# A change to a kernel

A Trainium2 kernel in raw Bass. Each change is traced through the code before it is run; then its result is given, and at the end why.

## The inputs

From the reference program:

~~~python
kernel_name = 'mk_hybrid_d1_jaxref_r8_8713a9'
~~~

The reference program's inputs, by name, type and shape:

~~~text
L0_attn_a_x: float32 [8, 256, 128]
L0_attn_a_Wq: float32 [128, 128]
L0_attn_a_bq: float32 [128]
L0_attn_a_Wk: float32 [128, 128]
L0_attn_a_bk: float32 [128]
L0_attn_a_Wv: float32 [128, 128]
L0_attn_a_bv: float32 [128]
L0_attn_a_Wo: float32 [128, 128]
L0_attn_a_bo: float32 [128]
L0_attn_b_W_K: float32 [16, 64, 128]
L0_attn_b_W_Q: float32 [16, 64, 128]
L0_attn_b_W_V: float32 [16, 64, 128]
L0_attn_b_W_O: float32 [128, 1024]
L0_ffn_centroids: float32 [8, 128]
L0_ffn_ln_g: float32 [8, 128]
L0_ffn_ln_b: float32 [8, 128]
L0_ffn_w1: float32 [8, 512, 128]
L0_ffn_b1: float32 [8, 512]
L0_ffn_w2: float32 [8, 128, 512]
L0_ffn_b2: float32 [8, 128]
~~~

## The kernel

This version passes the check below. Parts that the changes do not touch are left out, as marked.

~~~python
from contextlib import ExitStack
import concourse.bass as bass
from concourse import mybir
F32 = mybir.dt.float32
BF16 = mybir.dt.bfloat16
I32 = mybir.dt.int32
ALU = mybir.AluOpType
ACT = mybir.ActivationFunctionType
AX = mybir.AxisListType
P = 128
NB = 8
L = 256
T = L // P
NT = NB * T
D = 128
EPS = 1e-5
HA = 16
# ... lines 18 to 34 left out
RELOAD = ((0, 1), (1, 4), (4, 6), (6, 8))
RING = 4
BLOCKS = 3
MASKED = -1e30
NE = 8
# ... lines 40 to 50 stand in the diff
XS_AT = WR * WP + XR * ROW + 2 * F
# ... lines 52 to 63 stand in the diff
    r = np.arange(P)
    c[:, C_ID:C_ID + P] = np.eye(P)
    c[:, C_BEFORE:C_BEFORE + P] = r[:, None] < r[None]
    c[:, C_CAUSAL:C_CAUSAL + P] = np.where(r[None] > r[:, None], MASKED, 0.0)
# ... lines 68 to 80 stand in the diff
    r = np.arange(P)
    to = np.zeros((P, 2, 2 * HA), np.float32)
# ... lines 83 to 88 left out
def view(tile, offset, dims, rows=P):
    step = tile[:].ap[0][0]
    return bass.AP(tile, offset, [[step, rows]] + [list(d) for d in dims])
class Own:
    def __init__(self, eng, sem, per):
        self.eng, self.sem, self.per, self.n = eng, sem, per, 0
# ... lines 95 to 97 left out
    def after(self, ins):
        self.n += 1
        assert self.n <= self.per
        ins.then_inc(self.sem, 1)
        self.eng.wait_ge(self.sem, self.base + self.n)
def need(eng, sem, n):
    if not isinstance(n, int) or n > 0:
        eng.wait_ge(sem, n)
def hybrid_layer(nc, x_in, w_a, wo_a, b_a, bo_a, w_b, wo_b, cent, w1, w2, b2, sel_in, const, out):
    ctx = ExitStack()
    with ctx:
        def sb(name, shape, dt=F32):
            return ctx.enter_context(nc.sbuf_tensor(name, shape, dt))
# ... lines 111 to 114 left out
        ps = ctx.enter_context(nc.psum_tensor("ps", [P, 8 * 512], F32))
        wide = ps
        bank = [ps[:, (5 + i) * 512:(6 + i) * 512] for i in range(3)]
        cst = sb("cst", [P, C_COLS])
        ident = cst[:, C_ID:C_ID + P]
# ... lines 120 to 143 left out
        wps = sb("wps", [P, NE * WP])
        wring = [pv[:, i * WP:(i + 1) * WP] for i in range(WR)]
        w2s = sb("w2s", [P, NE * FC * D])
# ... lines 147 to 153 stand in the diff
        rr = sb("rr", [P, 2 * NT])
        rv = sb("rv", [P, NT])
        var2 = sb("var2", [P, NT])
# ... lines 157 to 169 left out
        hsum = sb("hsum", [P, NG * NE], BF16)
        row_f = sb("row_f", [P, NT])
        row = sb("row", [P, NT], I32)
        over = sb("over", [P, NE * JMAX])
        total_s = sb("total_s", [P, NE])
# ... lines 175 to 192 stand in the diff
        ys = [pv[:, XS_AT + (2 + i) * P:XS_AT + (3 + i) * P] for i in range(YR)]
        dest = [sb(f"dest{i}", [P, 1], I32) for i in range(YR)]
        xs_dram = nc.dram_tensor("sorted_in", (NE * NTOK, ROW), F32, kind="Internal").ap()
        x_dram = nc.dram_tensor("after_ffn", (NTOK, D), F32, kind="Internal").ap()
# ... lines 197 to 207 left out
        (a_ve, a_rs, a_xn, a_xT, a_xTs, a_proj, a_qkv, a_p, a_s, a_lm, a_e, a_w, a_ex, a_pv, a_sum, a_y,
         a_x, a_vs, a_df, a_z) = sems("a_", "ve rs xn xT xTs proj qkv p s lm e w ex pv sum y x vs df z")
        in_f, in_b, in_r, filled, in_back = sems("", "in_f in_b in_r filled in_back")
        (n_ve, n_rs) = sems("n_", "ve rs")
        (f_ve, f_rs, f_cf, f_vh, f_res, f_vT, f_vTs, f_aff, f_oh, f_am, f_ea, f_al, f_rank, f_row, f_hs, f_total,
         f_tab, f_sent, f_tx, f_xs, f_h, f_ha, f_hv, f_y, f_ys) = sems(
            "f_", "ve rs cf vh res vT vTs aff oh am ea al rank row hs total tab sent tx xs h ha hv y ys")
        f_ld, f_wl = [sem(f"f_ld{i}") for i in range(XR)], [sem(f"f_wl{i}") for i in range(WR)]
        f_st = [sem(f"f_st{i}") for i in range(YR)]
        (b_w, b_xn, b_xT, b_xTs, b_j, b_qk, b_vp, b_v, b_s, b_mx, b_e, b_r, b_n, b_t, b_pa, b_pd, b_pv,
# ... lines 218 to 241 stand in the diff
            return n[0] * STEPS + n[1]
        def ok(n):
# ... lines 244 to 247 left out
        def group_at(n):
            return divmod(nth(n) - 2 * STEPS - 1, 2 * STEPS)
# ... lines 250 to 272 left out
        def _(sp):
            xv = x_in.rearrange("b (t p) d -> t p b d", p=P)
            xr = xres[:].rearrange("p (n d) -> p n d", d=D)
            def load_x(i):
                sp.dma_start(xr[:, 4 * i:4 * i + 4, :], xv[i // 2][:, i % 2 * 4:i % 2 * 4 + 4, :]).then_inc(in_x[i], 16)
            load_x(0)
            sp.dma_start(cst[:], const).then_inc(in_c, 16)
            load_x(1)
            sp.dma_start(wa[:], w_a).then_inc(in_a, 16)
            sp.dma_start(ba[:], b_a).then_inc(in_a, 16)
            load_x(2)
            load_x(3)
            sp.dma_start(bo_r[:], bo_a).then_inc(in_a, 16)
            sp.dma_start(sel[:], sel_in).then_inc(in_a, 16)
            sp.dma_start(woa[:], wo_a).then_inc(in_a, 16)
            for dst, src in ((cent_s, cent), (wps, w1), (w2s, w2)):
                sp.dma_start(dst[:], src).then_inc(in_f, 16)
            sp.dma_start(b2s[:], bass.AP(b2.tensor, 0, [[0, P], [1, NE * D]])).then_inc(in_f, 16)
            for dst, src in ((wb, w_b), (wob, wo_b)):
                sp.dma_start(dst[:], src).then_inc(in_b, 16)
# ... lines 293 to 328 stand in the diff
            nc.gpsimd.memset(view(kT, 0, [[W_A, NB], [1, P]]), 0.0)
            nc.gpsimd.memset(view(vT, 0, [[W_A, NB], [1, P]]), 0.0)
            nc.gpsimd.memset(zero[:], 0.0)
            nc.gpsimd.memset(ones_bf[:], 1.0).then_inc(zeroed, 1)
# ... lines 333 to 338 left out
            def add_up(r):
# ... lines 340 to 347 left out
                nc.gpsimd.tensor_tensor(view(sum2, r % RP * 4 * P, [[2 * P, 2], [1, 2 * P]]),
                                        view(sum4, 0, [[4 * P, 2], [1, 2 * P]]),
                                        view(sum4, 2 * P, [[4 * P, 2], [1, 2 * P]]), ALU.add).then_inc(a_sum, 1)
# ... lines 351 to 357 left out
            def dispatch(k, g, tiles=range(GT)):
                n = k * NG + g + 1
                pool.wait_ge(f_row, n)
                pool.wait_ge(f_vh, n)
                pool.wait_ge(f_res, n)
                pool.wait_ge(f_al, n)
                for i in tiles:
                    t = g * GT + i
# ... lines 366 to 374 stand in the diff
            pool.wait_ge(filled, 16)
            for g in range(NG):
# ... lines 377 to 384 stand in the diff
                nc.gpsimd.tensor_tensor(view(rstd, lo, [[NB, T], [1, n]]), view(veps, lo, [[NB, T], [1, n]]),
                                        view(mhalf, 0, [[n, T], [1, n]]), ALU.pow).then_inc(n_rs, 1)
# ... lines 387 to 395 left out
            def step(b, j):
# ... lines 397 to 399 left out
                    powers_b(j + 1)
# ... lines 401 to 420 stand in the diff
                act.wait_ge(a_xT, u + 1)
                need(act, a_proj, 3 * (u - 1))
                nc.scalar.copy(xnT[:, u % 2 * UL:(u % 2 + 1) * UL], bank[0]).then_inc(a_xTs, 1)
            def projected(u, i):
# ... lines 425 to 429 left out
                nc.scalar.activation(dst, view(wide, (6, 7, 4)[i] * 512, [[P, 4], [1, P]]), ACT.Identity,
                                     bias=ba[:, i:i + 1]).then_inc(a_qkv, 1)
# ... lines 432 to 437 left out
            def exps_a(t):
                act.wait_ge(a_lm, t + 1)
                e, n = t * SLOTS * P, rest(t) * P
                nc.scalar.activation(ex[:, e + n:e + n + P], smax[:, t * P:(t + 1) * P], ACT.Exp, scale=-ISCALE_A)
# ... lines 442 to 448 stand in the diff
            for u in range(NU):
# ... lines 450 to 457 left out
            def residual(k, g):
                n = k * NG + g + 1
                act.wait_ge(f_cf, n)
                for t in range(g * GT, (g + 1) * GT):
                    x = place_of(k, t) * D
                    last = nc.scalar.activation(pack[:, t * ROW + D:t * ROW + 2 * D], xres[:, x:x + D],
                                                ACT.Identity, bias=shift[:, t:t + 1], scale=plus[:, t:t + 1])
                last.then_inc(f_res, 1)
            def turned_v(k, g):
                n = k * NG + g
                act.wait_ge(f_vT, n + 1)
                need(act, f_aff, n)
                nc.scalar.copy(vTt[:], bank[k][:]).then_inc(f_vTs, 1)
            def exps(k, g):
# ... lines 472 to 504 stand in the diff
                    turned_v(0, g)
                if g > 0:
                    exps(0, g - 1)
            act.wait_ge(in_f, 4 * 16)
            ffn(0)
            def exp_b(n, x):
                act.wait_ge(b_mx, 2 * nth(n) + x + 1)
                for hh in range(2):
                    for t in range(T):
                        o, m = p_at(n, x, hh, t), m_at(n, x) + t * 2 + hh
                        c = (2 * x + hh) * 512 + t * P
                        last = nc.scalar.activation(pb[:, o:o + (t + 1) * P], wide[:, c:c + (t + 1) * P], ACT.Exp,
                                                    bias=nmax[:, m:m + 1], scale=-1.0, accum_out=psum[:, m:m + 1])
                last.then_inc(b_e, 1)
            def copy_p(n, x, hh):
# ... lines 520 to 522 left out
                nc.scalar.copy(pT[:, c:c + BLOCKS * P], bank[hh][:, 0:BLOCKS * P]).then_inc(b_pa, 1)
            def copy_v(n, i):
                act.wait_ge(b_vp, nth(n) + 3)
                c = (i % 2 * HB + i // 2 * 8) * DHB
                nc.scalar.copy(vb[:, c:c + 8 * DHB], bank[2][:]).then_inc(b_v, 1)
# ... lines 528 to 536 stand in the diff
                    copy_p(n, 1, 1)
                if some(bv) and j != 1 or some(b) and j == 1:
# ... lines 539 to 555 stand in the diff
            def turn_xn(u):
# ... lines 557 to 582 left out
            def total(t):
# ... lines 584 to 650 left out
            def turn_v(k, g):
                pe.wait_ge(f_vh, k * NG + g + 1)
                need(pe, f_vTs, k * NG + g)
                for i in range(GT):
                    t = g * GT + i
                    last = nc.tensor.transpose(bank[k][:, i * P:(i + 1) * P], pack[:, t * ROW:t * ROW + D], ident)
                last.then_inc(f_vT, 1)
            def affinity(k, g):
                pe.wait_ge(f_vTs, k * NG + g + 1)
                for i in range(GT):
                    c = aff_at[k][g] + i * NE
                    last = nc.tensor.matmul(wide[:, c:c + NE], vTt[:, i * P:(i + 1) * P], cent_s[:], start=True, stop=True)
                last.then_inc(f_aff, 1)
            def rank(k, g):
# ... lines 665 to 668 left out
                to, at = wide, rank_at[k][g]
                nc.tensor.matmul(to[:, at:at + GT * NE], before[:], onehot[:, c:c + GT * NE], start=True,
                                 stop=False, skip_group_check=True)
                for i in range(GT - 1):
# ... lines 673 to 731 stand in the diff
            for g in range(NG + 1):
# ... lines 733 to 781 left out
            def turn_p(n, x):
                pe.wait_ge(b_n, 2 * nth(n) + x + 1)
                for hh in (1, 0):
# ... lines 785 to 793 left out
                    else:
                        need(pe, b_pd, nth(n))
# ... lines 796 to 802 stand in the diff
                    for c in range(BLOCKS):
# ... lines 804 to 820 left out
            def step(b, j):
# ... lines 822 to 837 left out
                if 0 <= h < NG - 1 and d == 3:
                    pe.wait_ge(b_pa, 3 * nth(n) + 3)
                    turn_v(1, h)
# ... lines 841 to 862 stand in the diff
            def xtile(b, t):
                return xres[:, bass.ds((t * NB + b) * D, D)]
            def statistics(tiles, cols, done):
# ... lines 866 to 872 left out
                nc.vector.tensor_scalar(view(veps, lo, cols), view(mv, 2 * lo + 1, [[2 * d, n] for d, n in cols]), EPS,
                                        None, ALU.add).then_inc(done, 1)
# ... lines 875 to 994 left out
            def spread(g):
                lo = g * GT
                var = view(fmv, 2 * lo + 1, [[2, GT]])
                one, two = vv[:, 2 * lo:2 * lo + GT], vv[:, 2 * lo + GT:2 * lo + 2 * GT]
                fo.after(nc.vector.tensor_scalar(one, var, EPS, None, ALU.add))
                fo.after(nc.vector.reciprocal(rv[:, lo:lo + GT], one))
                fo.after(nc.vector.tensor_tensor(var2[:, lo:lo + GT], var, rv[:, lo:lo + GT], ALU.mult))
                nc.vector.tensor_scalar(two, var2[:, lo:lo + GT], EPS, None, ALU.add).then_inc(f_ve, 1)
# ... lines 1003 to 1018 left out
            def choose(k, g):
# ... lines 1020 to 1031 left out
            def count(k, g):
                lo = g * GT
                own = slice(lo, lo + GT)
                dve.wait_ge(f_oh, k * NG + g + 1)
                with nc.allow_low_precision(reason="counts of at most GT, exact in bfloat16"):
                    nc.vector.tensor_reduce(hsum[:, g * NE:(g + 1) * NE], view(onehot, lo * NE, [[1, NE], [NE, GT]]),
                                            AX.X, ALU.add).then_inc(f_hs, 1)
                fo.after(nc.vector.scalar_tensor_tensor(arg[:, own], amax[:, own], -1.0, root2[:, own],
                                                        ALU.mult, ALU.mult))
                nc.vector.tensor_scalar(arg[:, own], arg[:, own], 80.0, None, ALU.min).then_inc(f_am, 1)
            def place(k, g):
                lo = g * GT
                own = slice(lo, lo + GT)
                dve.wait_ge(f_rank, k * NG + g + 1)
                fo.after(nc.vector.tensor_tensor(experts_of(pick, lo, GT), view(wide, rank_at[k][g], [[NE, GT], [1, NE]]),
                                                 experts_of(onehot, lo, GT), ALU.mult))
                fo.after(nc.vector.tensor_reduce(row_f[:, own], experts_of(pick, lo, GT), AX.X, ALU.add))
                nc.vector.tensor_copy(row[:, own], row_f[:, own]).then_inc(f_row, 1)
# ... lines 1050 to 1126 stand in the diff
                means(0, g)
                spread(g)
            for g in range(NG + 2):
# ... lines 1130 to 1134 left out
                if 0 <= g - 1 < NG:
                    choose(0, g - 1)
# ... lines 1137 to 1142 stand in the diff
            nc.vector.tensor_scalar(wb[:, 0:HB * DHB], wb[:, 0:HB * DHB], float(DHB) ** -0.5, None,
                                    ALU.mult).then_inc(b_w, 1)
            def statistics_b(q):
                lo, hi = RELOAD[q]
# ... lines 1147 to 1188 left out
            def step(b, j):
# ... lines 1190 to 1223 left out
                if 0 <= h < NG - 1:
# ... lines 1225 to 1227 left out
                    if d == 1:
                        spread(h)
                    if d == 2:
# ... lines 1231 to 1239 stand in the diff
            dve.wait_ge(f_sent, NT * 16)
            nc.vector.tensor_copy(view(pack, 2 * D + 1, [[GT * ROW, NG], [2 * ROW, T], [ROW, 2]]),
                                  view(cst, C_TOKEN, [[2, NG], [NB, T], [1, 2]]))
# ... lines 1243 to 1254 stand in the diff
    import concourse.bacc as bacc
    from concourse.bass_utils import run_bass_kernel_spmd as run
# ... lines 1257 to 1282 left out
~~~

## The check

Each version is built for the chip and then run in the instruction-level simulator with its race detector on. The run must end, and the outputs must be finite and agree with the reference within bounds. A version can fail by a data race, a semaphore race, a deadlock, NaN or inf, wrong values, a read of memory that it has not written, or a refusal by the build. The simulator fills memory that was never written with NaN and refuses most reads of bytes that still belong to an earlier tile.

## Change 1, to the kernel above

~~~diff
--- before.py
+++ after.py
@@ -40,11 +40,18 @@
 F = 512
 FC = F // P
 NTOK = NB * L
-NSLOT = (NTOK + NE * (P - 1)) // P
-NDYN = NSLOT - NE
-JMAX = NTOK // P - 1
 GT = 4
 NG = NT // GT
+PASS = ((0, 1, 2, 3), (0, 1, 2), (3,))
+PTOK = tuple(len(g) * GT * P for g in PASS)
+NSLOT = tuple((n + NE * (P - 1)) // P for n in PTOK)
+NDYN = tuple(n - NE for n in NSLOT)
+S0 = (0, NSLOT[0], NSLOT[0] + NSLOT[1], sum(NSLOT))
+D0 = (0, NDYN[0], NDYN[0] + NDYN[1])
+START = (0, 0, PTOK[1])
+RUN = ((S0[0], S0[1]), (S0[1], S0[3]))
+NDMAX = max(NDYN)
+JMAX = NTOK // P - 1
 ROW = 2 * D + 2
 WP = F + FC + 2
 XR, WR, YR = 8, 4, 4
@@ -52,12 +59,12 @@
 SKIP = 4096.0
 C_ID, C_BEFORE, C_OPEN, C_CAUSAL, C_FIRST, C_UPTO = 0, 128, 256, 384, 512, 520
 C_SLOT = C_UPTO + NE * NE
-C_NEXT = C_SLOT + NDYN
-C_FULL = C_NEXT + NDYN
+C_NEXT = C_SLOT + NDMAX
+C_FULL = C_NEXT + NDMAX
 C_TOKEN = C_FULL + JMAX
 C_PART = C_TOKEN + NT
 C_REGION = C_PART + 1
-C_COLS = C_REGION + GT * NE
+C_COLS = C_REGION + 2 * GT * NE
 def constants():
     import numpy as np
     c = np.zeros((P, C_COLS), np.float32)
@@ -68,13 +75,14 @@
     c[:, C_FIRST:C_FIRST + NE] = NE - np.arange(NE)
     e = np.arange(NE)
     c[:, C_UPTO:C_UPTO + NE * NE] = (e[None] <= e[:, None]).astype(np.float32).reshape(-1)
-    c[:, C_SLOT:C_SLOT + NDYN] = np.arange(NDYN)
-    c[:, C_NEXT:C_NEXT + NDYN] = P * (1 + np.arange(NDYN))
+    c[:, C_SLOT:C_SLOT + NDMAX] = np.arange(NDMAX)
+    c[:, C_NEXT:C_NEXT + NDMAX] = P * (1 + np.arange(NDMAX))
     c[:, C_FULL:C_FULL + JMAX] = P * (1 + np.arange(JMAX))
     n = np.arange(NT)
     c[:, C_TOKEN:C_TOKEN + NT] = r[:, None] + P * (n // NB) + L * (n % NB)
     c[:, C_PART] = r
     c[:, C_REGION:C_REGION + GT * NE] = np.tile(NTOK * e, GT)
+    c[:, C_REGION + GT * NE:C_COLS] = np.tile(NTOK * e + START[2], GT)
     return c
 def selections():
     import numpy as np
@@ -147,7 +155,7 @@
         b2s = sb("b2s", [P, NE * D])
         before = sb("before", [P, P], BF16)
         ones_bf = sb("ones_bf", [P, P], BF16)
-        region = sb("region", [1, GT * NE], BF16)
+        region = sb("region", [1, 2 * GT * NE], BF16)
         zero = sb("zero", [P, 8 * ROW])
         fmv = sb("fmv", [P, NT * 2])
         vv = sb("vv", [P, 2 * NT])
@@ -175,18 +183,18 @@
         extra = sb("extra", [P, NE])
         upto = sb("upto", [P, NE * NE])
         end = sb("end", [P, NE])
-        past = sb("past", [P, NDYN * NE])
-        owner_f = sb("owner_f", [P, NDYN])
-        own_w2 = sb("own_w2", [P, NDYN], I32)
-        own_wp = sb("own_wp", [P, NDYN], I32)
+        past = sb("past", [P, NDMAX * NE])
+        owner_f = sb("owner_f", [P, NDMAX])
+        own_w2 = sb("own_w2", [P, NDMAX], I32)
+        own_wp = sb("own_wp", [P, NDMAX], I32)
         step_r = sb("step_r", [P, NE])
         step_v = sb("step_v", [P, NE])
-        past2 = sb("past2", [P, NDYN * NE])
-        first_f = sb("first_f", [P, NDYN])
-        first_r = sb("first_r", [P, NDYN], I32)
-        past3 = sb("past3", [P, NDYN * NE])
-        valid = sb("valid", [P, NDYN])
-        skip = sb("skip", [P, NSLOT])
+        past2 = sb("past2", [P, NDMAX * NE])
+        first_f = sb("first_f", [P, NDMAX])
+        first_r = sb("first_r", [P, NDMAX], I32)
+        past3 = sb("past3", [P, NDMAX * NE])
+        valid = sb("valid", [P, NDMAX])
+        skip = sb("skip", [P, S0[3]])
         xs = [pv[:, WR * WP + i * ROW:WR * WP + (i + 1) * ROW] for i in range(XR)]
         xsT = [pv[:, XS_AT + i * P:XS_AT + (i + 1) * P] for i in range(2)]
         hT = [pv[:, WR * WP + XR * ROW + i * F:WR * WP + XR * ROW + (i + 1) * F] for i in range(2)]
@@ -218,24 +226,40 @@
          b_z, b_o, b_x) = sems("b_", "w xn xT xTs j qk vp v s mx e r n t pa pd pv z o x")
         own_ln, own_sm, own_sum, own_f = sems("own_", "ln sm sum f")
         block = ctx.enter_context(nc.Block())
-        def loaded(tile, engine, limit):
+        def loaded(tile, n, engine, limit):
             return nc.values_load_multi_w_load_instructions(
-                tile[0:1, :], engines=[engine], min_val=0, max_val=limit,
+                tile[0:1, 0:n], engines=[engine], min_val=0, max_val=limit,
                 skip_runtime_bounds_check_because="clamped on the chip to this range")[1]
-        def landed(k, s, ring, total=NSLOT):
-            return 16 * (k * ((total - 1 - s % ring) // ring + 1) + s // ring)
-        def wait_all(eng, sem_list, k, total):
+        def slot(m):
+            q = sum(m >= S0[i] for i in (1, 2))
+            return q, m - S0[q]
+        def dyn(m):
+            q, s = slot(m)
+            return D0[q] + s - NE
+        def landed(i, ring):
+            return 16 * (i // ring)
+        def wait_all(eng, sem_list, total):
+            n = len(sem_list)
             for i, sm in enumerate(sem_list):
-                eng.wait_ge(sm, landed(k + 1, i, len(sem_list), total))
-        def w1_of(s):
-            return (wps, s * WP) if s < NE else (wring[(s - NE) % WR], 0)
+                eng.wait_ge(sm, 16 * ((total - 1 - i) // n + 1))
+        def w1_of(m):
+            s = slot(m)[1]
+            return (wps, s * WP) if s < NE else (wring[dyn(m) % WR], 0)
+        def depth(m):
+            return 2 if slot(m)[0] == 0 else 1
         jb = wide[:, 4 * 512:5 * 512]
         wb_ = [wide[:, i * 512:(i + 1) * 512] for i in range(5)]
-        aff_at = ((2 * 512, 6 * 512, 2 * 512, 6 * 512), (5 * 512, 5 * 512, 5 * 512, 2 * 512))
-        rank_at = ((7 * 512, 3 * 512, 7 * 512, 3 * 512), (5 * 512, 5 * 512, 5 * 512, 3 * 512))
-        total_at = 0
-        turned_ps = (bank[0], wb_[2])
-        hid_act, hid_dve = (bank[1], wb_[3]), (bank[2], wb_[4])
+        aff_at = ((2 * 512, 6 * 512, 2 * 512, 6 * 512), 4 * (5 * 512,))
+        rank_at = ((7 * 512, 3 * 512, 7 * 512, 3 * 512), 4 * (5 * 512,))
+        total_at = (0, 5 * 512 + 64, 5 * 512 + 64)
+        def turned_ps(m):
+            return (bank[0], wb_[2])[m % 2] if m < S0[1] else wb_[1]
+        def hid_act(m):
+            return ((bank[1], wb_[3]) if m < S0[1] else (wb_[2], wb_[3]))[m % 2]
+        def hid_dve(m):
+            return ((bank[2], wb_[4]) if m < S0[1] else (wb_[4], bank[2]))[m % 2]
+        def y_ps(m):
+            return wb_[m % 2 if m < S0[1] else 0][:, 0:D]
         def at(b, j):
             return (b + j // STEPS, j % STEPS)
         def nth(n):
@@ -293,36 +317,41 @@
             sp.wait_ge(zeroed, 1)
             sp.dma_start(xs_dram.rearrange("(p n r) d -> p n (r d)", p=P, r=8),
                          view(zero, 0, [[0, NE * NTOK // P // 8], [1, 8 * ROW]])).then_inc(filled, 16)
-            def slots(k):
-                def load(s):
-                    need(sp, f_ys, k * NSLOT + max(s - XR + 1, 0))
-                    src = xs_dram[s * NTOK:s * NTOK + P, :] if s < NE else xs_dram[bass.ds(at_r[s - NE], P), :]
-                    sp.dma_start(xs[s % XR][:], src).then_inc(f_ld[s % XR], 16)
+            def slots(q):
+                def load(m):
+                    s = m - S0[q]
+                    need(sp, f_ys, max(m - XR + 1, 0))
+                    src = xs_dram[s * NTOK + START[q]:s * NTOK + START[q] + P, :] if s < NE else \
+                        xs_dram[bass.ds(at_r[s - NE], P), :]
+                    sp.dma_start(xs[m % XR][:], src).then_inc(f_ld[m % XR], 16)
                 def load_w(d):
-                    need(sp, f_y, k * NSLOT + (NE + d - WR + 1 if d >= WR else 0))
-                    sp.dma_start(wring[d % WR][:], w1[:, bass.ds(at_w[d], WP)]).then_inc(f_wl[d % WR], 16)
-                sp.wait_ge(f_sent, (k + 1) * NT * 16)
-                for s in range(NE):
-                    load(s)
-                sp.wait_ge(f_tab, k + 1)
-                at_r = loaded(first_r, mybir.EngineType.SP, NE * NTOK - P)
-                at_w = loaded(own_wp, mybir.EngineType.SP, (NE - 1) * WP)
-                for d in range(WR):
+                    before = [m for m in range(S0[3]) if slot(m)[1] >= NE and dyn(m) == D0[q] + d - WR]
+                    need(sp, f_y, before[0] + 1 if before else 0)
+                    place = (D0[q] + d) % WR
+                    sp.dma_start(wring[place][:], w1[:, bass.ds(at_w[d], WP)]).then_inc(f_wl[place], 16)
+                sp.wait_ge(f_sent, (NT if q == 0 else 2 * NT - GT if q == 1 else 2 * NT) * 16)
+                for m in range(S0[q], S0[q] + NE):
+                    load(m)
+                sp.wait_ge(f_tab, q + 1)
+                at_r = loaded(first_r, NDYN[q], mybir.EngineType.SP, NE * NTOK - P)
+                at_w = loaded(own_wp, NDYN[q], mybir.EngineType.SP, (NE - 1) * WP)
+                for d in range(min(WR, NDYN[q])):
                     load_w(d)
-                for s in range(NE, NSLOT):
-                    load(s)
+                for s in range(NE, NSLOT[q]):
+                    load(S0[q] + s)
                     if s - NE >= WR + 3:
                         load_w(s - NE - 3)
-                for d in range(NDYN - 3, NDYN):
+                for d in range(max(NDYN[q] - 3, WR), NDYN[q]):
                     load_w(d)
             slots(0)
-            wait_all(sp, f_st, 0, NSLOT)
+            wait_all(sp, f_st, S0[1])
             bv = x_dram.rearrange("(b t p) d -> t p b d", p=P, t=T)
             for i, (lo, hi) in enumerate(RELOAD):
                 for t in range(T):
                     sp.dma_start(xr[:, t * NB + lo:t * NB + hi, :], bv[t][:, lo:hi, :]).then_inc(in_x[i], 16)
             slots(1)
-            wait_all(sp, f_st, 1, NSLOT)
+            slots(2)
+            wait_all(sp, f_st, S0[3])
         @block.gpsimd
         def _(pool):
             nc.gpsimd.memset(mhalf[:], -0.5)
@@ -366,9 +395,9 @@
                     nc.gpsimd.indirect_dma_start(
                         out=xs_dram, out_offset=bass.IndirectOffsetOnAxis(ap=row[:, t:t + 1], axis=0),
                         in_=pack[:, t * ROW:(t + 1) * ROW], in_offset=None).then_inc(f_sent, 16)
-            def give_back(k, s, place):
-                q = s % YR
-                pool.wait_ge(f_ys, k * NSLOT + s + 1)
+            def give_back(m, place):
+                q = m % YR
+                pool.wait_ge(f_ys, m + 1)
                 nc.gpsimd.indirect_dma_start(
                     out=place, out_offset=bass.IndirectOffsetOnAxis(ap=dest[q][:, 0:1], axis=0),
                     in_=ys[q][:], in_offset=None, bounds_check=NTOK - 1, oob_is_err=False).then_inc(f_st[q], 16)
@@ -377,8 +406,8 @@
                 powers(0, g)
             for g in range(NG):
                 dispatch(0, g)
-            for s in range(NSLOT):
-                give_back(0, s, x_dram)
+            for m in range(*RUN[0]):
+                give_back(m, x_dram)
             def powers_b(q):
                 lo, n = RELOAD[q][0], RELOAD[q][1] - RELOAD[q][0]
                 pool.wait_ge(n_ve, q + 1)
@@ -401,20 +430,23 @@
                 h, d = group_at(n)
                 if 0 <= h < NG - 1 and d == 2:
                     powers(1, h)
-                if 0 <= h < NG - 1 and d == 7:
-                    dispatch(1, h, [0])
-                if 1 <= h and d < GT - 1:
-                    dispatch(1, h - 1, [d + 1])
-            for i in range(XR):
-                pool.wait_ge(f_ld[i], landed(1, i, XR))
+                if 0 <= h < NG - 1 and d >= 6:
+                    dispatch(1, h, [d - 6])
+                if 1 <= h and d < GT - 2:
+                    dispatch(1, h - 1, [d + 2])
+            wait_all(pool, f_ld, S0[1])
             powers_b(0)
             powers_b(1)
             all_steps(step, 0, 0)
-            dispatch(1, NG - 2)
+            dispatch(1, NG - 2, range(1, GT))
             powers(1, NG - 1)
-            dispatch(1, NG - 1)
-            for s in range(NSLOT):
-                give_back(1, s, out.rearrange("b l d -> (b l) d"))
+            for m in range(*RUN[1]):
+                give_back(m, out.rearrange("b l d -> (b l) d"))
+                i = m - S0[1] - 9
+                if 0 <= i < GT:
+                    if i == 0:
+                        pool.wait_ge(f_sent, (2 * NT - GT) * 16)
+                    dispatch(1, NG - 1, [i])
         @block.scalar
         def _(act):
             def turned(u):
@@ -442,7 +474,7 @@
                 nc.scalar.activation(ex[:, e:e + n], ex[:, e:e + n], ACT.Exp, scale=ISCALE_A).then_inc(a_e, 1)
             act.wait_ge(in_c, 16)
             nc.scalar.copy(before[:], cst[:, C_BEFORE:C_BEFORE + P])
-            nc.scalar.copy(region[:], cst[0:1, C_REGION:C_REGION + GT * NE]).then_inc(in_r, 1)
+            nc.scalar.copy(region[:], cst[0:1, C_REGION:C_COLS]).then_inc(in_r, 1)
             turned(0)
             act.wait_ge(in_a, 5 * 16)
             act.wait_ge(zeroed, 1)
@@ -472,33 +504,37 @@
                 act.wait_ge(f_am, k * NG + g + 1)
                 nc.scalar.activation(ea[:, g * GT:(g + 1) * GT], arg[:, g * GT:(g + 1) * GT],
                                      ACT.Exp).then_inc(f_ea, 1)
+            def normed(m):
+                tile, c = w1_of(m)
+                act.wait_ge(f_tx, m + 1)
+                need(act, f_h, m - 1)
+                if slot(m)[1] >= NE:
+                    act.wait_ge(f_wl[dyn(m) % WR], landed(dyn(m), WR) + 16)
+                nc.scalar.activation(xsT[m % 2][:], turned_ps(m)[:, 0:P], ACT.Identity,
+                                     bias=tile[:, c + F + FC + 1:c + F + FC + 2],
+                                     scale=tile[:, c + F + FC:c + F + FC + 1]).then_inc(f_xs, 1)
+            def hidden(m):
+                tile, b = w1_of(m)
+                act.wait_ge(f_h, m + 1)
+                need(act, f_y, m - 1)
+                for c in (0, 1):
+                    last = nc.scalar.activation(hT[m % 2][:, c * P:(c + 1) * P], hid_act(m)[:, c * P:(c + 1) * P],
+                                                ACT.Relu, bias=tile[:, b + F + c:b + F + c + 1])
+                last.then_inc(f_ha, 1)
             def ffn(k):
-                def normed(s):
-                    m = k * NSLOT + s
-                    tile, c = w1_of(s)
-                    act.wait_ge(f_tx, m + 1)
-                    need(act, f_h, m - 1)
-                    if s >= NE:
-                        act.wait_ge(f_wl[(s - NE) % WR], landed(k, s - NE, WR, NDYN) + 16)
-                    nc.scalar.activation(xsT[s % 2][:], turned_ps[s % 2][:, 0:P], ACT.Identity,
-                                         bias=tile[:, c + F + FC + 1:c + F + FC + 2],
-                                         scale=tile[:, c + F + FC:c + F + FC + 1]).then_inc(f_xs, 1)
-                def hidden(s):
-                    m = k * NSLOT + s
-                    tile, b = w1_of(s)
-                    act.wait_ge(f_h, m + 1)
-                    need(act, f_y, m - 1)
-                    for c in (0, 1):
-                        last = nc.scalar.activation(hT[s % 2][:, c * P:(c + 1) * P],
-                                                    hid_act[s % 2][:, c * P:(c + 1) * P], ACT.Relu,
-                                                    bias=tile[:, b + F + c:b + F + c + 1])
-                    last.then_inc(f_ha, 1)
-                normed(0)
-                normed(1)
-                for s in range(NSLOT):
-                    hidden(s)
-                    if s + 2 < NSLOT:
-                        normed(s + 2)
+                lo, hi = RUN[k]
+                normed(lo)
+                normed(lo + 1)
+                for m in range(lo, hi):
+                    hidden(m)
+                    if m + 2 < hi:
+                        normed(m + 2)
+                    if k == 1 and m - lo == 4:
+                        turned_v(1, NG - 1)
+                    if k == 1 and m - lo == 6:
+                        residual(1, NG - 1)
+                    if k == 1 and m - lo == 8:
+                        exps(1, NG - 1)
             for g in range(NG + 1):
                 if g < NG:
                     residual(0, g)
@@ -528,9 +564,12 @@
             def step(b, j):
                 n, n1 = (b, j), at(b, j + 1)
                 bv = b + j // 2
+                h, d = group_at(n)
                 if ok(n):
                     copy_p(n, 0, 1)
                     copy_p(n, 0, 0)
+                if 0 <= h < NG - 1 and d == 5:
+                    exps(1, h)
                 if ok(n1):
                     exp_b(n1, 0)
                 if ok(n):
@@ -539,17 +578,11 @@
                     copy_v(n, (j + 2) % STEPS)
                 if ok(n1):
                     exp_b(n1, 1)
-                h, d = group_at(n)
                 if 0 <= h < NG - 1 and d == 3:
                     turned_v(1, h)
                     residual(1, h)
-                if 0 <= h < NG - 1 and d == 5:
-                    exps(1, h)
             act.wait_ge(f_sent, NT * 16)
             all_steps(step, 3, 0)
-            residual(1, NG - 1)
-            turned_v(1, NG - 1)
-            exps(1, NG - 1)
             ffn(1)
         @block.tensor
         def _(pe):
@@ -673,59 +706,66 @@
                     nc.tensor.matmul(view(to, at + (i + 1) * NE, [[NE, GT - 1 - i], [1, NE]]), ones_bf[:],
                                      view(onehot, c + i * NE, [[0, GT - 1 - i], [1, NE]]), start=False, stop=False,
                                      skip_group_check=True)
-                for h in range(g):
+                for h in range(0 if (k, g) != (1, NG - 1) else g, g):
                     nc.tensor.matmul(view(to, at, [[NE, GT], [1, NE]]), ones_bf[:],
                                      view(hsum, h * NE, [[0, GT], [1, NE]]), start=False, stop=False,
                                      skip_group_check=True)
-                nc.tensor.matmul(to[:, at:at + GT * NE], ones_bf[0:1, :], region[:], start=False, stop=True,
-                                 skip_group_check=True).then_inc(f_rank, 1)
-            def totals(k):
-                pe.wait_ge(f_hs, (k + 1) * NG)
-                for h in range(NG):
-                    last = nc.tensor.matmul(wide[:, total_at:total_at + NE], ones_bf[:],
-                                            hsum[:, h * NE:(h + 1) * NE], start=h == 0, stop=h == NG - 1)
+                r = GT * NE if (k, g) == (1, NG - 1) else 0
+                nc.tensor.matmul(to[:, at:at + GT * NE], ones_bf[0:1, :], region[:, r:r + GT * NE], start=False,
+                                 stop=True, skip_group_check=True).then_inc(f_rank, 1)
+            def totals(q):
+                pe.wait_ge(f_hs, (NG, 2 * NG - 1, 2 * NG)[q])
+                for h in PASS[q]:
+                    last = nc.tensor.matmul(wide[:, total_at[q]:total_at[q] + NE], ones_bf[:],
+                                            hsum[:, h * NE:(h + 1) * NE], start=h == PASS[q][0],
+                                            stop=h == PASS[q][-1])
                 last.then_inc(f_total, 1)
+            def turn_x(m):
+                pe.wait_ge(f_ld[m % XR], landed(m, XR) + 16)
+                need(pe, f_xs, m + 1 - depth(m))
+                nc.tensor.transpose(turned_ps(m)[:, 0:P], xs[m % XR][:, 0:D], ident).then_inc(f_tx, 1)
+            def hidden(m):
+                tile, b = w1_of(m)
+                pe.wait_ge(f_xs, m + 1)
+                need(pe, f_ha, m - 1)
+                need(pe, f_hv, m - 1)
+                for c in range(FC):
+                    last = nc.tensor.matmul((hid_act, hid_dve)[c // 2](m)[:, c % 2 * P:(c % 2 + 1) * P],
+                                            tile[:, b + c * P:b + (c + 1) * P], xsT[m % 2][:], start=True, stop=True)
+                last.then_inc(f_h, 1)
+            def output(m, at_e):
+                s = slot(m)[1]
+                pe.wait_ge(f_ha, m + 1)
+                pe.wait_ge(f_hv, m + 1)
+                need(pe, f_ys, m + 1 - depth(m))
+                for c in range(FC):
+                    w = w2s[:, s * F + c * D:s * F + (c + 1) * D] if s < NE else \
+                        w2s[:, bass.ds(at_e[s - NE] + c * D, D)]
+                    last = nc.tensor.matmul(y_ps(m), hT[m % 2][:, c * P:(c + 1) * P], w, start=c == 0, stop=c == FC - 1)
+                last.then_inc(f_y, 1)
             def ffn(k):
-                def turn_x(s):
-                    m = k * NSLOT + s
-                    pe.wait_ge(f_ld[s % XR], landed(k, s, XR) + 16)
-                    need(pe, f_xs, m - 1)
-                    nc.tensor.transpose(turned_ps[s % 2][:, 0:P], xs[s % XR][:, 0:D],
-                                        ident).then_inc(f_tx, 1)
-                def hidden(s):
-                    m = k * NSLOT + s
-                    tile, b = w1_of(s)
-                    pe.wait_ge(f_xs, m + 1)
-                    need(pe, f_ha, m - 1)
-                    need(pe, f_hv, m - 1)
-                    for c in range(FC):
-                        last = nc.tensor.matmul((hid_act, hid_dve)[c // 2][s % 2][:, c % 2 * P:(c % 2 + 1) * P],
-                                                tile[:, b + c * P:b + (c + 1) * P], xsT[s % 2][:], start=True,
-                                                stop=True)
-                    last.then_inc(f_h, 1)
-                def output(s):
-                    m = k * NSLOT + s
-                    pe.wait_ge(f_ha, m + 1)
-                    pe.wait_ge(f_hv, m + 1)
-                    need(pe, f_ys, m - 1)
-                    for c in range(FC):
-                        w = w2s[:, s * F + c * D:s * F + (c + 1) * D] if s < NE else \
-                            w2s[:, bass.ds(at_e[s - NE] + c * D, D)]
-                        last = nc.tensor.matmul(wide[:, s % 2 * 512:s % 2 * 512 + D], hT[s % 2][:, c * P:(c + 1) * P], w,
-                                                start=c == 0, stop=c == FC - 1)
-                    last.then_inc(f_y, 1)
-                turn_x(0)
-                turn_x(1)
-                for s in range(NSLOT):
-                    hidden(s)
-                    if s + 2 < NSLOT:
-                        turn_x(s + 2)
-                    if s > 0:
-                        if s - 1 == NE - 2:
-                            pe.wait_ge(f_tab, k + 1)
-                            at_e = loaded(own_w2, mybir.EngineType.PE, (NE - 1) * F)
-                        output(s - 1)
-                output(NSLOT - 1)
+                lo, hi = RUN[k]
+                at_e = []
+                turn_x(lo)
+                turn_x(lo + 1)
+                for m in range(lo, hi):
+                    if k == 1 and m - lo == 5:
+                        turn_v(1, NG - 1)
+                    if k == 1 and m - lo == 7:
+                        affinity(1, NG - 1)
+                    if k == 1 and m - lo == 10:
+                        rank(1, NG - 1)
+                        totals(2)
+                    hidden(m)
+                    if m + 2 < hi:
+                        turn_x(m + 2)
+                    if m > lo:
+                        q, s = slot(m - 1)
+                        if s == NE - 2:
+                            pe.wait_ge(f_tab, q + 1)
+                            at_e = loaded(own_w2, NDYN[q], mybir.EngineType.PE, (NE - 1) * F)
+                        output(m - 1, at_e)
+                output(hi - 1, at_e)
             pe.wait_ge(a_x, NU)
             pe.wait_ge(in_r, 1)
             pe.wait_ge(in_f, 4 * 16)
@@ -796,7 +836,7 @@
                         h, d = group_at(n)
                         if 0 <= h < NG - 1 and d == 5:
                             pe.wait_ge(f_oh, NG + h + 1)
-                        if 0 <= h < NG - 1 and d == 7:
+                        if 0 <= h < NG - 1 and d == 6:
                             pe.wait_ge(f_row, NG + h + 1)
                         if n[1] == 1:
                             need(pe, b_x, n[0])
@@ -841,22 +881,20 @@
                 if 0 <= h < NG - 1 and d == 4:
                     pe.wait_ge(b_pd, nth(n) + 1)
                     affinity(1, h)
-                if 0 <= h < NG - 1 and d == 6:
+                if 0 <= h < NG - 1 and d == 5:
                     pe.wait_ge(b_pd, nth(n) + 1)
                     rank(1, h)
+                    if h == NG - 2:
+                        totals(1)
                 if j == 1 and some(b + 1):
                     turn_xb(b + 1)
                 if j == 0 and some(b - 1):
                     out_proj_b(n)
                 if ok(n):
                     values_b(n)
-            pe.wait_ge(f_ys, NSLOT)
+            pe.wait_ge(f_ys, S0[1])
             pe.wait_ge(b_w, 1)
             all_steps(step, 3, 1)
-            turn_v(1, NG - 1)
-            affinity(1, NG - 1)
-            rank(1, NG - 1)
-            totals(1)
             ffn(1)
         @block.vector
         def _(dve):
@@ -1050,77 +1088,94 @@
                 dve.wait_ge(f_ea, k * NG + g + 1)
                 fo.after(nc.vector.tensor_scalar(pmax[:, own], ea[:, own], 1.0, None, ALU.add))
                 nc.vector.reciprocal(view(pack, lo * ROW + 2 * D, [[ROW, GT]]), pmax[:, own]).then_inc(f_al, 1)
-            def tables(k):
-                dve.wait_ge(f_total, k + 1)
-                total = wide[:, total_at:total_at + NE]
-                ov = over[:].rearrange("p (e j) -> p e j", j=JMAX)
-                nc.vector.tensor_copy(total_s[:], total)
-                fo.after(nc.vector.tensor_tensor(ov, view(wide, total_at, [[1, NE], [0, JMAX]]),
-                                                 view(cst, C_FULL, [[0, NE], [1, JMAX]]), ALU.is_gt))
+            def take_totals(q):
+                dve.wait_ge(f_total, q + 1)
+                fo.after(nc.vector.tensor_copy(total_s[:], wide[:, total_at[q]:total_at[q] + NE]))
+                fo.after(nc.vector.tensor_scalar(skip[:, S0[q]:S0[q] + NE], total_s[:], cst[:, C_PART:C_PART + 1],
+                                                 SKIP, ALU.is_le, ALU.mult))
+            def tables(q):
+                nd, jm = NDYN[q], PTOK[q] // P - 1
+                ov = over[:, 0:NE * jm].rearrange("p (e j) -> p e j", j=jm)
+                fo.after(nc.vector.tensor_tensor(ov, view(total_s, 0, [[1, NE], [0, jm]]),
+                                                 view(cst, C_FULL, [[0, NE], [1, jm]]), ALU.is_gt))
                 fo.after(nc.vector.tensor_reduce(extra[:], ov, AX.X, ALU.add))
                 up = upto[:].rearrange("p (a b) -> p a b", b=NE)
                 fo.after(nc.vector.tensor_tensor(up, view(cst, C_UPTO, [[NE, NE], [1, NE]]),
                                                  view(extra, 0, [[0, NE], [1, NE]]), ALU.mult))
                 nc.vector.tensor_scalar(step_r[:], extra[:], -float(P), float(NTOK), ALU.mult, ALU.add)
                 fo.after(nc.vector.tensor_reduce(end[:], up, AX.X, ALU.add))
-                pa = past[:].rearrange("p (s e) -> p s e", e=NE)
-                fo.after(nc.vector.tensor_tensor(pa, view(end, 0, [[0, NDYN], [1, NE]]),
-                                                 view(cst, C_SLOT, [[1, NDYN], [0, NE]]), ALU.is_le))
-                fo.after(nc.vector.tensor_reduce(owner_f[:], pa, AX.X, ALU.add))
-                nc.vector.tensor_scalar(own_wp[:], owner_f[:], float(NE - 1), float(WP), ALU.min, ALU.mult)
-                fo.after(nc.vector.tensor_scalar(own_w2[:], owner_f[:], float(NE - 1), float(F), ALU.min, ALU.mult))
-                pa2 = past2[:].rearrange("p (s e) -> p s e", e=NE)
-                fo.after(nc.vector.tensor_tensor(pa2, pa, view(step_r, 0, [[0, NDYN], [1, NE]]), ALU.mult))
-                fo.after(nc.vector.tensor_reduce(first_f[:], pa2, AX.X, ALU.add))
-                fo.after(nc.vector.tensor_tensor(first_f[:], first_f[:], cst[:, C_NEXT:C_NEXT + NDYN], ALU.add))
-                nc.vector.tensor_scalar(first_r[:], first_f[:], float(NE * NTOK - P), None,
-                                        ALU.min).then_inc(f_tab, 1)
-                nc.vector.tensor_scalar(skip[:, 0:NE], total_s[:], cst[:, C_PART:C_PART + 1], SKIP, ALU.is_le,
-                                        ALU.mult)
+                pa = past[:, 0:nd * NE].rearrange("p (s e) -> p s e", e=NE)
+                fo.after(nc.vector.tensor_tensor(pa, view(end, 0, [[0, nd], [1, NE]]),
+                                                 view(cst, C_SLOT, [[1, nd], [0, NE]]), ALU.is_le))
+                fo.after(nc.vector.tensor_reduce(owner_f[:, 0:nd], pa, AX.X, ALU.add))
+                nc.vector.tensor_scalar(own_wp[:, 0:nd], owner_f[:, 0:nd], float(NE - 1), float(WP), ALU.min, ALU.mult)
+                fo.after(nc.vector.tensor_scalar(own_w2[:, 0:nd], owner_f[:, 0:nd], float(NE - 1), float(F), ALU.min, ALU.mult))
+                pa2 = past2[:, 0:nd * NE].rearrange("p (s e) -> p s e", e=NE)
+                fo.after(nc.vector.tensor_tensor(pa2, pa, view(step_r, 0, [[0, nd], [1, NE]]), ALU.mult))
+                fo.after(nc.vector.tensor_reduce(first_f[:, 0:nd], pa2, AX.X, ALU.add))
+                fo.after(nc.vector.tensor_tensor(first_f[:, 0:nd], first_f[:, 0:nd], cst[:, C_NEXT:C_NEXT + nd], ALU.add))
+                nc.vector.tensor_scalar(first_r[:, 0:nd], first_f[:, 0:nd], float((NE - 1) * NTOK + PTOK[q] - P),
+                                        float(START[q]), ALU.min, ALU.add).then_inc(f_tab, 1)
                 nc.vector.tensor_tensor(step_v[:, 0:NE - 1], total_s[:, 1:NE], total_s[:, 0:NE - 1], ALU.subtract)
                 fo.after(nc.vector.memset(step_v[:, NE - 1:NE], -4.0 * NTOK))
                 fo.after(nc.vector.scalar_tensor_tensor(step_v[:], extra[:], float(P), step_v[:], ALU.mult, ALU.add))
-                pa3 = past3[:].rearrange("p (s e) -> p s e", e=NE)
-                fo.after(nc.vector.tensor_tensor(pa3, pa, view(step_v, 0, [[0, NDYN], [1, NE]]), ALU.mult))
-                fo.after(nc.vector.tensor_reduce(valid[:], pa3, AX.X, ALU.add))
-                fo.after(nc.vector.scalar_tensor_tensor(valid[:], valid[:], total_s[:, 0:1],
-                                                        cst[:, C_NEXT:C_NEXT + NDYN], ALU.add, ALU.subtract))
-                fo.after(nc.vector.tensor_scalar(skip[:, NE:], valid[:], cst[:, C_PART:C_PART + 1], SKIP, ALU.is_le,
+                pa3 = past3[:, 0:nd * NE].rearrange("p (s e) -> p s e", e=NE)
+                fo.after(nc.vector.tensor_tensor(pa3, pa, view(step_v, 0, [[0, nd], [1, NE]]), ALU.mult))
+                fo.after(nc.vector.tensor_reduce(valid[:, 0:nd], pa3, AX.X, ALU.add))
+                fo.after(nc.vector.scalar_tensor_tensor(valid[:, 0:nd], valid[:, 0:nd], total_s[:, 0:1],
+                                                        cst[:, C_NEXT:C_NEXT + nd], ALU.add, ALU.subtract))
+                fo.after(nc.vector.tensor_scalar(skip[:, S0[q] + NE:S0[q + 1]], valid[:, 0:nd], cst[:, C_PART:C_PART + 1], SKIP, ALU.is_le,
                                                  ALU.mult))
+            def before_y(m, at_e):
+                q, s = m % YR, slot(m)[1]
+                dve.wait_ge(f_ld[m % XR], landed(m, XR) + 16)
+                need(dve, f_st[q], landed(m, YR))
+                t = xs[m % XR]
+                b2e = b2s[:, s * D:(s + 1) * D] if s < NE else b2s[:, bass.ds(at_e[s - NE] // FC, D)]
+                nc.vector.tensor_tensor(dest[q][:], t[:, 2 * D + 1:ROW], skip[:, m:m + 1], ALU.max)
+                fo.after(nc.vector.scalar_tensor_tensor(t[:, D:2 * D], b2e, t[:, 2 * D:2 * D + 1], t[:, D:2 * D],
+                                                        ALU.mult, ALU.add))
+            def hidden(m):
+                tile, b = w1_of(m)
+                dve.wait_ge(f_h, m + 1)
+                need(dve, f_y, m - 1)
+                for c in (2, 3):
+                    last = nc.vector.tensor_scalar(hT[m % 2][:, c * P:(c + 1) * P],
+                                                   hid_dve(m)[:, (c - 2) * P:(c - 1) * P],
+                                                   tile[:, b + F + c:b + F + c + 1], 0.0, ALU.add, ALU.max)
+                last.then_inc(f_hv, 1)
+            def finish(m):
+                dve.wait_ge(f_y, m + 1)
+                t = xs[m % XR]
+                nc.vector.scalar_tensor_tensor(ys[m % YR][:], y_ps(m), t[:, 2 * D:2 * D + 1], t[:, D:2 * D], ALU.mult,
+                                               ALU.add).then_inc(f_ys, 1)
             def ffn(k):
-                def before_y(s):
-                    q = s % YR
-                    dve.wait_ge(f_ld[s % XR], landed(k, s, XR) + 16)
-                    need(dve, f_st[q], landed(k, s, YR))
-                    t = xs[s % XR]
-                    b2e = b2s[:, s * D:(s + 1) * D] if s < NE else b2s[:, bass.ds(at_e[s - NE] // FC, D)]
-                    nc.vector.tensor_tensor(dest[q][:], t[:, 2 * D + 1:ROW], skip[:, s:s + 1], ALU.max)
-                    fo.after(nc.vector.scalar_tensor_tensor(t[:, D:2 * D], b2e, t[:, 2 * D:2 * D + 1], t[:, D:2 * D],
-                                                            ALU.mult, ALU.add))
-                def hidden(s):
-                    m = k * NSLOT + s
-                    tile, b = w1_of(s)
-                    dve.wait_ge(f_h, m + 1)
-                    need(dve, f_y, m - 1)
-                    for c in (2, 3):
-                        last = nc.vector.tensor_scalar(hT[s % 2][:, c * P:(c + 1) * P],
-                                                       hid_dve[s % 2][:, (c - 2) * P:(c - 1) * P],
-                                                       tile[:, b + F + c:b + F + c + 1], 0.0, ALU.add, ALU.max)
-                    last.then_inc(f_hv, 1)
-                def finish(s):
-                    dve.wait_ge(f_y, k * NSLOT + s + 1)
-                    t = xs[s % XR]
-                    nc.vector.scalar_tensor_tensor(ys[s % YR][:], wide[:, s % 2 * 512:s % 2 * 512 + D],
-                                                   t[:, 2 * D:2 * D + 1], t[:, D:2 * D], ALU.mult,
-                                                   ALU.add).then_inc(f_ys, 1)
-                for s in range(NSLOT):
+                lo, hi = RUN[k]
+                at_e = []
+                for m in range(lo, hi):
+                    q, s = slot(m)
                     if s == NE:
-                        at_e = loaded(own_w2, mybir.EngineType.DVE, (NE - 1) * F)
-                    before_y(s)
-                    hidden(s)
-                    if s > 0:
-                        finish(s - 1)
-                finish(NSLOT - 1)
+                        at_e = loaded(own_w2, NDYN[q], mybir.EngineType.DVE, (NE - 1) * F)
+                    before_y(m, at_e)
+                    hidden(m)
+                    if m > lo:
+                        finish(m - 1)
+                    if k == 1 and m - lo == 0:
+                        spread(NG - 1)
+                    if k == 1 and m - lo == 1:
+                        tables(1)
+                    if k == 1 and m - lo == 2:
+                        norm(1, NG - 1)
+                    if k == 1 and m - lo == 7:
+                        choose(1, NG - 1)
+                    if k == 1 and m - lo == 8:
+                        count(1, NG - 1)
+                    if k == 1 and m - lo == 10:
+                        place(1, NG - 1)
+                        take_totals(2)
+                    if k == 1 and m - lo == 13:
+                        tables(2)
+                finish(hi - 1)
             dve.wait_ge(a_x, NU)
             nc.vector.tensor_copy(view(pack, 2 * D + 1, [[ROW, NT]]), cst[:, C_TOKEN:C_TOKEN + NT])
             for g in range(2):
@@ -1137,6 +1192,7 @@
                     count(0, g - 1)
                 if 0 <= g - 2:
                     place(0, g - 2)
+            take_totals(0)
             tables(0)
             ffn(0)
             dve.wait_ge(in_b, 2 * 16)
@@ -1231,9 +1287,10 @@
                         norm(1, h)
                     if d == 4:
                         choose(1, h)
+                        count(1, h)
                     if d == 5:
-                        count(1, h)
-                    if d == 6:
+                        if h == NG - 2:
+                            take_totals(1)
                         place(1, h)
             statistics_b(0)
             norm_b(0)
@@ -1243,12 +1300,6 @@
             all_steps(step, 3, 1)
             dve.wait_ge(b_x, NB)
             means(1, NG - 1)
-            spread(NG - 1)
-            norm(1, NG - 1)
-            choose(1, NG - 1)
-            count(1, NG - 1)
-            place(1, NG - 1)
-            tables(1)
             ffn(1)
 def kernel(**inputs):
     import numpy as np
~~~

### Trace

1. The hunks in diff order.
 - Constants: `PASS`, `PTOK`=(2048,1536,512), `NSLOT`=(2048+1016)//128=23, (1536+1016)//128=19, (512+1016)//128=11; `NDYN`=(15,11,3); `S0`=(0,23,42,53); `D0`=(0,15,26); `START`=(0,0,1536); `RUN`=((0,23),(23,53)).
 - `cst` gains a second region row; `region`, `past`, `skip` and similar tiles are resized.
 - Helpers: `loaded` takes n; `landed`, `wait_all`, `w1_of`, `depth`; PSUM maps `aff_at`, `rank_at`, `total_at`, `turned_ps`, `hid_act`, `hid_dve`, `y_ps`.
 - SP `slots(q)`: three passes, with `f_ld`, `f_wl`, `f_sent`, `f_tab`.
 - Pool: `give_back`, dispatch timing, and the last dispatch inside the give-back loop.
 - ACT, PE, DVE: global slot index m, group 3 of layer 1 moved inside `ffn(1)`, step d offsets, `take_totals` split from `tables`.

2. Ring counts. `landed(i, ring)`=16*(i//ring), the wait adds 16. For m=23, XR=8: tile 7, earlier loads 7, 15, so landed is 32 and the wait 48; correct for a continuous m. `wait_all(pool, f_ld, 23)`: i=7 gives 16*((22-7)//8+1)=32, since loads 7 and 15 exist and 23 does not. i=0 gives 48 (0, 8, 16). SP cannot post load 23 before the reload and f_sent, so no later increment meets that wait. `f_st` with YR=4: m needs landed(m,4), all earlier uses of that tile. Correct.

3. Weight ring. `load_w(d)` in pass q: global D0+d, previous user D0+d-4. For q=1,d=0: dyn 11, which is m=19, so f_y>=20. For q=2,d=0: dyn 22, pass 1 d=7, m=23+8+7=38, f_y>=39. For q=2, NDYN=3: `range(min(4,3))` loads 0..2; s from 8 to 10 has s-8>=7 never; the tail `range(max(0,4),3)` is empty. For q=1: first 4, then s-8>=7 at s=15..18 loads 4..7; the tail 8..10. For q=0: s=15..22 loads 4..11; tail 12..14. Every one is loaded once.

4. Is there a cycle on SP? Pass 2 waits f_sent 2*NT*16=1024, after all pass 1 loads. Pass 1's last load m=41 needs f_ys>=34, and its load_w(10) is dyn 25, previous dyn 21 = m 37, so f_y>=38. Then group 3 must be dispatched: Pool issues `dispatch(1,3,[i])` after give_back m=23+9+i, so m=32..35 with f_ys up to 36. Group 3 work: DVE place at m-lo=10, PE rank at m-lo=10, before hidden(33). PE's `totals(2)`, right after rank, waits f_hs from DVE count at m-lo=8 (m=31), which follows hidden(31) and finish(30). PE at m=33 has issued hidden up to 32 and output up to 31; DVE's hidden(31) needs f_h 32, done. PE's wait f_oh needs Pool or another engine's onehot, in left-out lines.

5. DVE at m-lo=10: before_y(33), hidden(33) needs f_h>=34, then finish(32), which needs f_y 33. PE: rank at m=33 first, then hidden(33), output(32). `totals(2)`, after rank, needs count, from DVE m=31. No cycle. DVE `choose` at m-lo=7 waits affinity, issued by PE at m-lo=7 before hidden(30); DVE choose follows hidden(30) and finish(29). Affinity needs f_vTs from ACT at m-lo=4 (after hidden(27) and normed(29)); PE's turn_v at m-lo=5, before hidden(28). ACT normed(29) needs f_tx 30, turn_x(29), issued by PE at m=27. ACT then waits f_vT from PE at m=28's start, after output(26), which needs f_ha/f_hv 27. Clear. turn_v needs f_vh, from norm at DVE m-lo=2 or its follower; PE reached m=28 after output(26). Clear.

6. ACT `residual` at m-lo=6 and `exps` at 8: exps waits f_am (count, DVE m=31) after ACT hidden(31), normed(33). normed(33) needs turn_x(33), PE at m=31. DVE count follows hidden(31), finish(30) needing output(30), PE at m=31. Clear. DVE place needs `f_rank`; take_totals(2) needs f_total 3, both from PE at m-lo=10. `tables(2)` at m-lo=13 (m=36) precedes slot m=50 (s=8) well.

7. Question: does `tables(2)` overwrite `first_r`, `own_w2`, `own_wp` while pass 1's register loads still read them? Pass 1: SP reads both after f_tab>=2, PE at m-1 with s==6, m=30, DVE at m=31. DVE's finish(35) at m=36 needs f_y 36, so PE is past m=30. For SP: its register loads precede its m=31 load, and DVE at m=36 waited f_ld for slots 31..36. Ordered. The reverse, `tables(1)` after pass 0, is at DVE m=24, after slots 23..24, and pass 0 reads ended.

8. `total_s` and `skip`: take_totals(1) at d==5 of h=2 waits f_total 2, and tables(1) runs later at m=24. take_totals(2) at m=33 precedes tables(2), after tables(1). `skip[:, S0[1]+8:]` is written by tables(1) at m=24, first read m=31. `skip[:,42:50]` written at m=33. All ahead of reads.

9. PSUM in run 1. Slots use bank 0 (y), bank 1 (turned), banks 2/3 (hid_act), 4 and 7 (hid_dve); `bank[1]` is bank 6 and `bank[2]` bank 7. `turn_v(1,3)` writes `bank[1]`=6; affinity, rank and totals(2) use bank 5. Total sits at column 64 of bank 5, rank at columns 0..31. totals(2) follows rank; its start clears bank 5's bits but rank's group has stopped, and data remain, as the Trainium skill's PSUM page states. Yet PE writes total in bank 5 while DVE's `place` reads rank in bank 5: f_rank is posted by rank's last matmul, then totals waits only `f_hs` 8, already met.

10. Follow that. `rank(1,NG - 1)` increments f_rank; `totals(2)` issues its one matmul (PASS[2]=(3,)) directly. DVE `place` waits `f_rank` then reads `view(wide, rank_at[1][3])` in bank 5. The totals matmul, N=8, is back to back, and the Trainium skill's PSUM page says a TensorE write and a VectorE read of one bank × quadrant at once collide, different addresses included. No wait orders the two accesses; the same pairing occurs with `totals(1)` in step d==5 of h=2: three matmuls after rank, while DVE at d==5 first does `take_totals(1)`, waiting f_total, before `place`. So that one is ordered.

11. For the last group the DVE order is `place(1, NG - 1)` then `take_totals(2)`, opposite to the d==5 site. PE's queue is in order and the final matmul of totals completes shortly after rank's. Does DVE arrive late? At m-lo=10 DVE does before_y(33), hidden(33) first, and hidden(33) waits `f_h` 34. PE issues hidden(33) after rank and totals(2), and matmuls complete in program order per the skill's TensorE page. So f_h>=34 implies the totals matmul is complete before `place`. The collision closes.

12. Other bank 5 orderings: PE rank writes bank 5 after DVE choose read affinity: rank needs f_oh, which choose posts last. Step h=2 aff/rank in bank 5, with `jb`=bank 4 and copies in `bank[0]`: turn_p waits f_oh at d==5 and f_row at d==6, printed. Rank at d==5 sits after the `b_pd` wait; bank 5 is then free of turn_p reads by DVE, and ACT's hh=0 read relies on left-out lines around `b_pa`.

13. d==5 cycle: rank(1,h) needs f_oh from choose at DVE d==4, ahead; f_row at d==6 follows place d==5. ACT exps at d==5 precedes exp_b and needs f_am from d==4. Pool dispatch at d>=6 sends tiles 0,1; next steps d 0,1 send tiles 2,3; h=2 sends 0 through all_steps' last step, then `range(1, GT)`. `d==7` tile 1 for h=2 would depend on whether a step with d=7 exists; Pool's f_sent 60 count requires exactly tile 0 once. group_at uses nth-9 over 8: the last step nth=NB*STEPS-1, with STEPS 4 gives 31-9=22, h=2,d=6. So d=7 is absent; the count is exact.

14. f_sent: Pool waits (64-4)*16=960 before group 3, so SP's pass 1 wait cannot be met by group 3 increments. SP loads from `xs_dram` in pass 1 race with group 3's scatter into the same tensor? Group 3 rows begin at START 1536 inside each region, via region[:,r:], and rank skips earlier hsum. Pass 1 dynamic reads clamp at (7*2048+1536-128), but an unused slot has owner 8 and first = sum(step_r)+128(d+1), clamped to 7*2048+1408: within expert 7's first 1536. Rows disjoint by value; the DRAM access is dynamic on both sides, and a detector seeing whole tensors would also have to judge pass 0's static loads against scatters, which f_sent orders. Here nothing orders scatter of group 3 (m=32..35) against SP's last loads of pass 1, up to m=41: f_ys allows load 41 at 34.

15. Are owned dynamic rows inside limits? A used slot lies below its expert's count, at most 1536, so reads stay under START. Pass 2: add 1536 after clamp to 7*2048+384, maximum 7*2048+1920, equal to `NE * NTOK - P`. Stale rows from layer 0 remain but skip masks them by `valid`. Bytes are disjoint.

16. Forecast: every PSUM, ring and table suspicion closes. The riskiest access is group 3's scatter into `xs_dram` during pass 1's loads, closed by disjoint rows through `START[2]` and the clamp; the next is bank 5, closed by `dve.wait_ge(f_h, m + 1)` in `hidden(33)`. A pass is the likelier result, with residual risk of a race.

Verdict before the run: it passes the check (chance of passing: 66 in 100).

### Result

The version passed the check.

## Why change 1 passed

A near version read memory that it had not written, or went out of bounds:

~~~text
RuntimeError: Attempt to read data for sbuf tensor skip (id: 75) accessed memory that's uninitialized
~~~

From that version to this one:

~~~diff
--- before.py
+++ after.py
@@ -1092,4 +1092,6 @@
                 dve.wait_ge(f_total, q + 1)
                 fo.after(nc.vector.tensor_copy(total_s[:], wide[:, total_at[q]:total_at[q] + NE]))
+                fo.after(nc.vector.tensor_scalar(skip[:, S0[q]:S0[q] + NE], total_s[:], cst[:, C_PART:C_PART + 1],
+                                                 SKIP, ALU.is_le, ALU.mult))
             def tables(q):
                 nd, jm = NDYN[q], PTOK[q] // P - 1
@@ -1115,6 +1117,4 @@
                 nc.vector.tensor_scalar(first_r[:, 0:nd], first_f[:, 0:nd], float((NE - 1) * NTOK + PTOK[q] - P),
                                         float(START[q]), ALU.min, ALU.add).then_inc(f_tab, 1)
-                nc.vector.tensor_scalar(skip[:, S0[q]:S0[q] + NE], total_s[:], cst[:, C_PART:C_PART + 1], SKIP, ALU.is_le,
-                                        ALU.mult)
                 nc.vector.tensor_tensor(step_v[:, 0:NE - 1], total_s[:, 1:NE], total_s[:, 0:NE - 1], ALU.subtract)
                 fo.after(nc.vector.memset(step_v[:, NE - 1:NE], -4.0 * NTOK))
~~~

The easiest break is the first slot of `ffn(1)`. `before_y(23)` reads `skip[:, m:m + 1]`, column 23, while `tables(1)` runs only at `m - lo == 1`, after `before_y(24)`.

In the version that passed, `take_totals(1)` writes `skip[:, S0[q]:S0[q] + NE]`, columns 23 to 30. The call stands under `if h == NG - 2:` at `d == 5`, before `ffn(1)` on the same in-order DVE stream, and `fo.after` waits for the write. Columns 31 to 41 come from `tables(1)` at m=24, before the read at m=31. For the last pass, `take_totals(2)` at m=33 writes 42 to 49, and `tables(2)` at m=36 writes 50 to 52.

The near version had the first write inside `tables(q)`, so columns 23 and 24 were read first. Its message names `skip` as uninitialized; it gives no column, so column 23 is likely. Pass 0 was safe there, because `tables(0)` precedes `ffn(0)`. The deciding rule is the checker's: a VectorE read of SBUF that was never written fails, as with `skip` here. The order comes from the code. The chip is not run.

The trace in hindsight. Step 8 comes nearest: it places `take_totals(1)` before `tables(1)` and says "All ahead of reads", but it never names columns 23 to 30 or their read at m=23, and step 16 ranks other accesses as riskiest.

With NT = 8 * 2 = 16, three counts are false. Step 4: "2*NT*16=1024" is 512. Step 13: "f_sent 60 count" is 28. Step 14: "(64-4)*16=960" is 448. Their conclusions stand. Step 1 also lists `past` as resized, but `NDMAX` is 15, equal to the old `NDYN` of 23 - 8, so its size is unchanged.

Step 10's "No wait orders the two accesses" is false; step 11 gives the `f_h` wait of 34.

Steps 5 and 12 lean on left-out lines; step 13 assumes STEPS 4 and the left-out `all_steps`. The pass settles these, and the `xs_dram` overlap in step 14, for the simulator only.

To carry over. When a table's computation is moved into the loop that reads it, check for each column which trip first reads it and which call writes it earlier, the static first columns separately from the later ones.
